# A change to a kernel

A Trainium2 kernel in Tile. Each change is traced through the code before it is run; then its result is given, and at the end why.

## The inputs

The reference program's inputs, by name, type and shape:

~~~text
x: float32 [8192, 32]
src: int32 [262144]
dst: int32 [262144]
edge_attr_32: float32 [262144, 32]
edge_attr_4: float32 [262144, 4]
edge_type_64: int32 [262144]
edge_weight: float32 [262144]
L0_gnn_weight: float32 [64, 32, 32]
L3_gnn_W1: float32 [32, 64]
L3_gnn_b1: float32 [64]
L3_gnn_W2: float32 [64, 256]
L3_gnn_b2: float32 [256]
L3_gnn_si_w0: float32 [8, 8]
L3_gnn_si_w1: float32 [8, 8]
~~~

## The kernel

This version passes the check below. Parts that the changes do not touch are left out, as marked.

~~~python
from contextlib import ExitStack
import numpy as np
import concourse.bacc as bacc
import concourse.bass as bass
import concourse.tile as tile
from concourse import mybir
from concourse._compat import with_exitstack
from concourse.bass_utils import run_bass_kernel_spmd
from concourse.masks import make_identity
FP = mybir.dt.float32
BF = mybir.dt.bfloat16
I32 = mybir.dt.int32
AF = mybir.ActivationFunctionType
OP = mybir.AluOpType
AX = mybir.AxisListType
PSUM = bass.MemoryType.PSUM
DRAM = bass.MemoryType.DRAM
P = 128
N = 8192
E = 262144
D = 32
R = 64
NB = N // P
EPS = 1e-5
ALPHA = 0.25
C110 = 1.0 / np.sqrt(3.0)
SI = 1.0 / np.sqrt(8.0)
TT = E // P
GT = 8
GG = TT // GT
WS = N // GG
WT = 32
LC = 8
NC = E // P
TG = 4
GE = TG * P
NPAD = NB * GE
NSLOT = E + NPAD
NG = NSLOT // GE
SG = 8
NSG = NG // SG
ST = SG * TG
NT = NSLOT // P
W = 40
BC = 16
CH = 64
CC = 512
NCC = P * D // CC
class Flow:
    def __init__(self, tc, engine, name):
        self.e, self.n, self.seen = engine, 0, {}
        self.sem = tc.alloc_semaphore(f"{name}_done")
    def after(self, *marks):
        for sem, n in filter(None, marks):
            if self.seen.get(id(sem), 0) < n:
                self.e.wait_ge(sem, n)
                self.seen[id(sem)] = n
        return self.e
    def mark(self, ins):
        ins.then_inc(self.sem, 1)
        self.n += 1
        self.seen_self = self.n
        return (self.sem, self.n)
class Landing:
    def __init__(self, tc, name):
        self.sem, self.n = tc.alloc_semaphore(name), 0
    def add(self, ins):
        ins.then_inc(self.sem, 16)
        self.n += 16
        return (self.sem, self.n)
    def mark(self):
        return (self.sem, self.n)
MS = 64
RG = 4
NU = N // 8
CB = 256
AW = 41200
@with_exitstack
def in_order(ctx: ExitStack, tc, x, a, w0, w1, b1, w2, si, keep):
    nc = tc.nc
    dram = ctx.enter_context(tc.tile_pool(name="fdram", bufs=1, space=DRAM))
    const = ctx.enter_context(tc.tile_pool(name="fconst", bufs=1))
    pool = ctx.enter_context(tc.tile_pool(name="fps", bufs=1, space=PSUM))
    m = {}
    m["ytab"] = dram.tile([N * R, D], FP, name="fytab")
    m["xtab"] = dram.tile([N, D], FP, name="fxtab")
    m["hist"] = dram.tile([GG + 4, 8, 16], FP, name="fhist")
    m["amat"] = dram.tile([P, NU * 512], FP, name="famat")
    m["cmat"] = dram.tile([P, NU * 512], BF, name="fcmat")
    def sb(name, shape, dt=FP):
        m[name] = const.tile(shape, dt, name="f_" + name)
# ... lines 92 to 104 left out
    m["bank"] = pool.tile([P, 8, 512], FP, name="bank")
    res = keep.tile([P, NB, D], FP, name="x_a")
    m["x_a"] = res
    bad = keep.tile([1, 1], I32, name="bad")
    with tc.tile_critical():
        raw_layers(tc, x, a, w0, w1, b1, w2, si, m, bad)
    return res, bad
def raw_layers(tc, x, a, w0, w1, b1, w2, si, m, bad):
    nc = tc.nc
    PE, V, A, G, S = (Flow(tc, e, n) for e, n in ((nc.tensor, "pe"), (nc.vector, "dve"), (nc.scalar, "act"),
# ... lines 115 to 120 left out
    class Carve:
        def __init__(self, at=0):
            self.at = at
        def __call__(self, *shape, dt=FP, parts=P):
# ... lines 125 to 130 left out
            assert self.at <= AW, self.at
            if len(shape) == 2:
                v = v.rearrange("p (a b) -> p a b", b=shape[1])
            elif len(shape) == 3:
                v = v.rearrange("p (a b c) -> p a b c", b=shape[1], c=shape[2])
            elif len(shape) == 4:
                v = v.rearrange("p (a b c d) -> p a b c d", b=shape[1], c=shape[2], d=shape[3])
            return v
    def load(q, sem, dest, source):
        return Landing(tc, sem).add(q.e.dma_start(dest, source))
    def now(f):
        return (f.sem, f.n)
    def own(f, ins):
        mk = f.mark(ins)
        f.after(mk)
        return mk
    cut = Carve()
    meta_l = cut(P, 32, dt=BF)
# ... lines 149 to 153 left out
    st_c = cut(2, 4, 2, 256, dt=BF)
    xg = cut(4, WT, D)
    oh = cut(2, 16, P)
    win = cut(GG, D)
# ... lines 158 to 184 left out
    x_in = load(A, "ld_xt", xT.rearrange("p j n -> p (j n)"), a["xT"])
    w_ld = Landing(tc, "ld_w0")
    for q in range(4):
        w_in = w_ld.add(S.e.dma_start(w0_s[q * D:(q + 1) * D, :], w0))
# ... lines 189 to 206 left out
    own(G, G.e.affine_select(out=mask, in_=mask, compare_op=OP.is_ge, fill=0.0, base=0,
                             pattern=[[-8, 16], [0, 16]], channel_multiplier=1))
# ... lines 209 to 224 left out
    def beginnings():
        V.after(dst_in, nxt_in, g2)
        own(V, V.e.tensor_tensor(nxt, dsti, nxt, op=OP.is_gt))
# ... lines 228 to 232 left out
        own(V, V.e.tensor_scalar(nxt, dsti, 4, None, op0=OP.arith_shift_right))
# ... lines 234 to 246 left out
        S.after(zm)
        h_ld = Landing(tc, "st_hist")
        for g in (0, GG + 2):
            h_ld.add(S.e.dma_start(hist[g:g + 2].rearrange("g h c -> (g h) c"), z[0:8, 0:32].rearrange("p (h c) -> p h c", c=16)))
# ... lines 251 to 280 left out
        S.after(hm)
        d_ld = Landing(tc, "ld_deg")
        for i in range(4):
            for h in range(2):
# ... lines 285 to 301 left out
        PE.after(vm, g3, *free)
        pm = PE.mark(PE.e.matmul(bank[:, 6, 0:1], upper, pre[:, f, 63:64], start=True, stop=True))
        V.after(pm)
        own(V, V.e.tensor_copy(small[:, 7:8], bank[:, 6, 0:1]))
        own(V, V.e.tensor_scalar(idx, pre[:, 1 - f, :], small[:, 7:8], None, op0=OP.add))
# ... lines 307 to 309 left out
        G.after(im)
        r_ld = Landing(tc, "ld_rec")
        for k in range(64):
            begun["rec"] = r_ld.add(indirect(rg[:, k].rearrange("p s f -> p (s f)"), a["rec"], idx[:, k:k + 1]))
        yield
        own(V, V.e.tensor_reduce(ok[:, 3:4], pre[:, f, :], AX.X, OP.max))
        own(V, V.e.tensor_scalar(ok[:, 0:1], ok[:, 0:1], float(P - 1), None, op0=OP.is_gt))
        own(V, V.e.tensor_scalar(ok[:, 1:2], ok[:, 1:2], 0.0, ok[:, 0:1], op0=OP.is_lt, op1=OP.max))
        own(V, V.e.tensor_scalar(ok[:, 2:3], ok[:, 2:3], 0.0, ok[:, 1:2], op0=OP.is_gt, op1=OP.max))
        om = V.mark(V.e.tensor_scalar(ok[:, 3:4], ok[:, 3:4], float(MS), ok[:, 2:3], op0=OP.is_gt, op1=OP.max))
        PE.after(om)
        pm = PE.mark(PE.e.matmul(bank[0:1, 6, 8:9], ok[:, 3:4], small[:, 1:2], start=True, stop=True))
        yield
        V.after(pm)
        own(V, V.e.tensor_copy(bad, bank[0:1, 6, 8:9]))
        V.after(src_in, row_in)
        begun["row"] = own(V, V.e.scalar_tensor_tensor(row, src, float(R), row, op0=OP.mult, op1=OP.add))
        yield
    def indirect(dest, table, ix):
        return G.e.indirect_dma_start(out=dest, out_offset=None, in_=table,
                                      in_offset=bass.IndirectOffsetOnAxis(ap=ix, axis=0))
    PE.after(x_in, w_in, g1, g3)
    y_ld = [Landing(tc, f"st_y{k}") for k in range(6)]
    freed = [None] * 6
    n = 0
    rest = beginnings()
    for j in range(NB // 4):
        for c in range(4):
            u = (4 * j + c) % 6
            ld = y_ld[u]
            A.after(ld.mark() if ld.n else None)
            V.after(ld.mark() if ld.n else None)
            for q in range(4):
                b = n % 6
                n += 1
                PE.after(freed[b])
                pm = PE.mark(PE.e.matmul(bank[:, b, :], xT[q * D:(q + 1) * D, j, :],
                                         w0_s[q * D:(q + 1) * D, c * 512:(c + 1) * 512], start=True, stop=True))
                Q = V if q == 1 else A
                Q.after(pm)
                o = ys[:, u, q, :]
                freed[b] = Q.mark(Q.e.tensor_copy(o, bank[:, b, :]) if Q is V else Q.e.activation(o, bank[:, b, :], AF.Copy))
            S.after(now(A), now(V))
            ld.add(S.e.dma_start(ytab[j * 4 * P * R:(j + 1) * 4 * P * R, :].rearrange(
                "(q p r) f -> p q (r f)", q=4, p=P)[:, :, c * 512:(c + 1) * 512], ys[:, u]))
            next(rest, None)
    for _ in rest:
        pass
    x_in = load(S, "ld_x", x_a, x.rearrange("(d p) f -> p d f", p=P))
    r0 = begun["row"]
    y_done = [ld.mark() for ld in y_ld]
    g_ld = [Landing(tc, f"gath{k}") for k in range(4)]
    state = {"n": 0}
    taken = [None] * 4
    def gathers(table, ix, s):
        k = state["n"] % 4
        state["n"] += 1
        G.after(taken[k])
        for t in range(WT):
            indirect(xg[:, k, t, :], table[:, :], ix[:, s * WT + t:s * WT + t + 1]).then_inc(g_ld[k].sem, 16)
        g_ld[k].n += 16 * WT
        return k, g_ld[k].mark()
    lnf, lns = m["lnf"], m["lns"]
    x_st = Landing(tc, "st_x")
    ln_last = [None]
    def normalize(l, c, acc, pm, x_in, x_out, x3=None):
        ds = slice(c * LC, (c + 1) * LC)
        y, yc, sq = (lnf[:, k].rearrange("p (d f) -> p d f", f=D) for k in range(3))
        V.after(pm, ln_last[0])
        read = own(V, V.e.tensor_add(y, acc.rearrange("p (d f) -> p d f", f=D), x_in[:, ds, :]))
        own(V, V.e.tensor_reduce(lns[:, 0], y, AX.X, OP.add))
        own(V, V.e.tensor_scalar(lns[:, 1], lns[:, 0], 1.0 / D, None, op0=OP.mult))
        vm = V.mark(V.e.tensor_sub(yc, y, lns[:, 1, :, None].to_broadcast([P, LC, D])))
        A.after(vm)
        V.after(A.mark(A.e.activation(sq, yc, AF.Square)))
        A.after(V.mark(V.e.tensor_reduce(lns[:, 2], sq, AX.X, OP.add)))
        V.after(A.mark(A.e.activation(lns[:, 0], lns[:, 2], AF.Sqrt, bias=eps, scale=1.0 / D)))
        own(V, V.e.reciprocal(lns[:, 3], lns[:, 0]))
        xo = x_out[:, ds, :]
        ln_last[0] = V.mark(V.e.tensor_tensor(xo, yc, lns[:, 3, :, None].to_broadcast([P, LC, D]), op=OP.mult))
        if x3 is not None:
            r1, r2 = y, sq
            V.after(ln_last[0])
            own(V, V.e.tensor_copy(x3[:, ds, 0:D], xo))
            own(V, V.e.tensor_sub(r1, xo, x3[:, ds, 0:D]))
            own(V, V.e.tensor_copy(x3[:, ds, D:2 * D], r1))
            own(V, V.e.tensor_sub(r2, r1, x3[:, ds, D:2 * D]))
            ln_last[0] = V.mark(V.e.tensor_copy(x3[:, ds, 2 * D:], r2))
        if l == 2:
            S.after(ln_last[0])
            x_st.add(S.e.dma_start(xtab.rearrange("(d p) f -> p d f", p=P)[:, ds, :], xo))
        return read
    def windows(c, acc, free):
        d0 = c * LC
        todo = []
        for j in [0, 1, 2, 3, -2, -1, 4]:
            lo, hi = 0, LC
            while 4 * (d0 + lo) + j < 0:
                lo += 1
            while 4 * (d0 + hi - 1) + j >= GG:
                hi -= 1
            if lo < hi:
                todo.append((j, lo, hi))
        wv = win.rearrange("p (d j) f -> p d j f", j=4)
        PE.after(*free)
        for n, (j, lo, hi) in enumerate(todo):
            g0 = 4 * (d0 + lo) + j
            ins = PE.e.matmul(acc[:, lo * D:hi * D].rearrange("p (d f) -> p d f", f=D),
                              shift[:, P - WS * j:2 * P - WS * j], wv[:, g0 // 4:g0 // 4 + hi - lo, g0 % 4, :],
                              start=(n == 0), stop=(n == len(todo) - 1))
        return PE.mark(ins)
    def ready(c):
        return min(GG, 4 * (LC * (c + 1) - 1) + 5)
    def one_hot(o, t, n):
        return V.e.tensor_tensor(o, iota[:, None, :].to_broadcast([P, n, P]),
                                 rel[:, t:t + n, None].to_broadcast([P, n, P]), op=OP.is_equal)
    def slots():
# ... lines 427 to 432 left out
        V.e.tensor_scalar(holdi, srci, 7, None, op0=OP.arith_shift_right)
        own(V, V.e.tensor_tensor(key, key, node[:, :, None].to_broadcast([P, 64, MS]), op=OP.subtract))
        own(V, V.e.tensor_scalar(key, key, 0.0, 1000.0, op0=OP.not_equal, op1=OP.mult))
        own(V, V.e.tensor_scalar(srci, srci, 127, None, op0=OP.bitwise_and))
# ... lines 437 to 442 left out
        for f, dest in ((0, meta_l), (1, meta_k), (2, meta_w)):
            for k4 in range(8):
# ... lines 445 to 447 left out
                for k in range(4):
                    kp = 4 * k4 + k
                    ins = PE.e.transpose(bank[:, 3 + b, k * P:(k + 1) * P],
                                         rg[:, 2 * kp:2 * kp + 2, :, f].rearrange("p h s -> p (h s)"), ident)
                pm = PE.mark(ins)
                A.after(pm)
                free[b] = A.mark(A.e.activation(dest[:, :, 4 * k4:4 * k4 + 4].rearrange("p n k -> p k n"),
                                                bank[:, 3 + b, :].rearrange("p (k n) -> p k n", n=P), AF.Copy))
        return now(A)
    oh_used = [None, None]
    bank_free = [None, None]
    st_ld = [Landing(tc, f"st_m{k}") for k in range(2)]
    w_up = [None]
    units = [0]
    def matrices(i):
        b, pp, k0 = i % 2, i // 2, 16 * (i % 2)
        WB = 24
# ... lines 465 to 475 left out
                                      w_ps[:, wo:wo + 16, None].to_broadcast([P, 16, 64]), op=OP.mult))
        PE.after(vm)
        for q in range(4):
            bk = 3 + 2 * (units[0] % 2)
            PE.after(bank_free[units[0] % 2])
            for j in range(4):
                for h in range(2):
                    hs_ = slice(64 * h, 64 * h + 64)
                    ins = PE.e.matmul(bank[:, bk + h, :].rearrange("p (c s j) -> p c s j", s=64, j=4)[:, :, :, j],
                                      oh_l[hs_, b, 4 * q + j, :], oh_k[hs_, b, 4 * q + j], start=True, stop=True)
            pm = PE.mark(ins)
            A.after(pm, st_ld[b].mark() if q == 0 and st_ld[b].n else None)
            A.e.activation(st_c[:, b, q], bank[:, bk:bk + 2, 0:256], AF.Copy)
            bank_free[units[0] % 2] = am = A.mark(A.e.activation(st_a[:, b, q], bank[:, bk:bk + 2, 256:512], AF.Copy))
            units[0] += 1
        oh_used[b] = pm
        S.after(am)
        st_ld[b].add(S.e.dma_start(amat[:, 2048 * i:2048 * (i + 1)], st_a[:, b].rearrange("p u h c -> p (u h c)")))
        st_ld[b].add(S.e.dma_start(cmat[:, 2048 * i:2048 * (i + 1)], st_c[:, b].rearrange("p u h c -> p (u h c)")))
    NS = TT // WT
    oh_free = [None, None]
    agg_free = [freed[0], freed[0]]
    acc_free = [None]
    G.after(r0, *y_done)
    V.after(*y_done)
    PE.after(*freed)
    FIRST = 2
    made = 0
    done = 0
    per = 512 // D
    for s in range(NS):
        if s == FIRST - 1:
            V.after(slots(), x_in)
        k, landed = gathers(ytab, row, s)
        g0 = s * WT // GT
        for h in range(2):
            V.after(oh_free[h])
            om = V.mark(one_hot(oh[:, h], s * WT + 16 * h, 16))
            PE.after(landed, om)
            for t in range(16):
                g = (s * WT + 16 * h + t) // GT
                bk = (g // per) % 2
                if t % GT == 0 and g % per == 0:
                    PE.after(agg_free[bk])
                c = g % per
                ins = PE.e.matmul(bank[:, bk, c * D:(c + 1) * D], oh[:, h, t, :], xg[:, k, 16 * h + t, :],
                                  start=(t % GT == 0), stop=(t % GT == GT - 1))
            oh_free[h] = pm = PE.mark(ins)
        taken[k] = pm
        g += 1
        if g % per == 0:
            A.after(pm)
            agg_free[bk] = am = A.mark(A.e.activation(win[:, g - per:g, :].rearrange("p g f -> p (g f)"),
                                                      bank[:, bk, :], AF.Copy))
            while done < NB // LC and ready(done) <= g:
                pm = windows(done, bank[:, 2, 0:LC * D], (acc_free[0], am))
                acc_free[0] = normalize(0, done, bank[:, 2, 0:LC * D], pm, x_a, x_b)
                done += 1
        if s >= FIRST:
            upto = min(CB, (s - FIRST + 1) * CB // (NS - FIRST - 1))
            while made < upto:
                matrices(made)
                made += 1
    stored = [ld.mark() for ld in st_ld]
    cut = Carve()
    buf = [cut(16384), cut(16384)]
    x3 = cut(NB, 3 * D, dt=BF)
    sums = cut(2, 512)
    end = (now(PE), now(V), now(A), *stored)
    S.after(*end)
    V.after(now(PE), now(A))
    A.after(now(PE), now(V))
    buf_free = [None, None]
    m_ld = [Landing(tc, f"ld_m{k}") for k in range(2)]
    seq = [(1, c) for c in range(32)] + [(2, c) for c in range(16)]
    land = {}
    def bring(n):
        if n < len(seq):
            l, c = seq[n]
            b = n % 2
            S.after(buf_free[b])
            if l == 1:
                land[n] = m_ld[b].add(S.e.dma_start(buf[b], amat[:, c * 16384:(c + 1) * 16384]))
            else:
                land[n] = m_ld[b].add(S.e.dma_start(buf[b].bitcast(BF), cmat[:, c * 32768:(c + 1) * 32768]))
    bring(0)
    bring(1)
# ... lines 563 to 568 left out
    def turn(l, c, n, am):
# ... lines 570 to 574 left out
        for d in range(nb):
            ins = PE.e.matmul(bank[:, 2 + o, (d0 + d) * D:(d0 + d + 1) * D], sums[0:kk, n % 2, d * P:(d + 1) * P],
                              stack[0:kk, :], start=True, stop=True)
        sum_free[n % 2] = pm = PE.mark(ins)
        if d0 + nb == LC:
            out_free[o] = normalize(l, c * nb // LC, bank[:, 2 + o, 0:LC * D], pm, x_b if l == 1 else x_a,
                                    x_a if l == 1 else x_b, x3 if l == 1 else None)
            outs[0] += 1
    for n, (l, c) in enumerate(seq):
        b = n % 2
        nn = 256 if l == 1 else 512
        if n == 32:
            turn(*pend)
            pend = None
            PE.after(ln_last[0])
        PE.after(land[n], sum_bank[b])
        mv = (buf[b] if l == 1 else buf[b].bitcast(BF)).rearrange("p (u h s j) -> p s u h j", h=2, s=64, j=4)
        for s in range(64):
            if l == 1:
                q = s % 4
                ins = PE.e.matmul(bank[q * D:(q + 1) * D, b, 0:256].rearrange("p (u h j) -> p u h j", h=2, j=4),
                                  x_b[:, s, :], mv[:, s], start=(s < 4), stop=(s >= 60), tile_position=(0, q * D))
            else:
                ins = PE.e.matmul(bank[0:96, b, 0:512].rearrange("p (u h j) -> p u h j", h=2, j=4),
                                  x3[:, s, :], mv[:, s], start=(s == 0), stop=(s == 63))
        buf_free[b] = pm = PE.mark(ins)
        bring(n + 2)
        kk = 128 if l == 1 else 96
        A.after(pm, sum_free[b])
        sum_bank[b] = am = A.mark(A.e.activation(
            sums[0:kk, b, 0:nn].rearrange("p (u j h) -> p u h j", h=2, j=4),
            bank[0:kk, b, 0:nn].rearrange("p (u h j) -> p u h j", h=2, j=4), AF.Copy))
        if pend:
            turn(*pend)
        pend = (l, c, n, am)
    turn(*pend)
    cut = Carve()
    xg = cut(4, WT, D)
    win = cut(GG, D)
    free = [now(PE), now(V), now(A)]
    taken[:] = [None] * 4
    G.after(*free)
    w1_s = cut(64)
    b1_s = cut(1)
    w2_s = cut(256)
    hs = cut(3, 512)
    si_s, sis = cut(P), cut(P)
    z = cut(NB, D)
    zx = cut(2, P)
    ef = cut(3, 2, 512)
    sh = cut(3, WT, 4)
    a0 = cut(2, WT, 16)
    vs = cut(WT, 8, 3)
    a1 = cut(WT, 8)
    vm = cut(2, WT, 3, 8)
    MW = 344
    NP, NO = 5, 5
    p = cut(NP, 4, MW)
    pr = cut(2, 4, 64)
    red = cut(2, 4, 8)
    oh = cut(NO, 4, P)
    r1 = cut(24)
    S.after(*free)
    V.after(*free)
    c_ld = Landing(tc, "ld_c")
    for q in range(4):
        c_ld.add(S.e.dma_start(w1_s[q * D:(q + 1) * D, :], w1))
    c_ld.add(S.e.dma_start(b1_s[0:64], b1))
    c_ld.add(S.e.dma_start(w2_s[0:65], w2))
    zm = V.mark(V.e.memset(si_s, 0.0))
    for k in range(3):
        hm = V.mark(V.e.memset(hs[64:65, k], 1.0))
    S.after(zm)
    for q in range(4):
        c_in = c_ld.add(S.e.dma_start(si_s[q * D:(q + 1) * D, q * D:(q + 1) * D], si))
    e_ld = [Landing(tc, f"ld_ef{k}") for k in range(3)]
    s_ld = [Landing(tc, f"ld_sh{k}") for k in range(3)]
    ef_free, sh_free = [None] * 3, [None] * 3
    NQ = TT // 4
    G.after(x_st.mark())
    batch = {}
    def fetch(s):
        k = s % 3
        S.after(ef_free[k], sh_free[k])
        e_in = e_ld[k].add(S.e.dma_start(ef[:, k], a["ea32"][:, 2 * s:2 * s + 2, :]))
        s_in = s_ld[k].add(S.e.dma_start(sh[:, k].rearrange("p t c -> p (t c)"),
                                         a["ea4"][:, 4 * s * WT:4 * (s + 1) * WT]))
        batch[s] = dict(e=e_in, s=s_in)
    def factors(s):
        k, landed = gathers(xtab, src, s)
        b = batch[s]
        b["xg"] = k
        shv = sh[:, s % 3]
        u = s % 2
        V.after(b["s"])
        sm = V.mark(V.e.tensor_scalar(shv, shv, ALPHA, None, op0=OP.mult))
        V.after(landed, sm)
        xv = xg[:, k]
        v = xv[:, :, 8:].rearrange("p t (i m) -> p t i m", m=3)
        vmk = V.mark(V.e.tensor_tensor(vs, v, shv[:, :, None, 1:4].to_broadcast([P, WT, 8, 3]), op=OP.mult))
        V.e.tensor_tensor(a0[:, u, :, 0:8], xv[:, :, 0:8], shv[:, :, 0:1].to_broadcast([P, WT, 8]), op=OP.mult)
        V.e.tensor_tensor(vm[:, u].rearrange("p t m i -> p t i m"), v,
                          shv[:, :, None, 0:1].to_broadcast([P, WT, 8, 3]), op=OP.mult)
        V.after(vmk)
        rm = V.mark(V.e.tensor_reduce(a1, vs, AX.X, OP.add))
        V.after(rm)
        b["f"] = V.mark(V.e.tensor_scalar(a0[:, u, :, 8:16], a1, float(C110), None, op0=OP.mult))
    V.after(c_in)
    V.after(V.mark(V.e.tensor_scalar(sis, si_s, float(SI), None, op0=OP.mult)))
    fetch(0)
    fetch(1)
    fetch(2)
    PE.after(*free)
    A.after(*free)
    sv = (V.sem, V.n)
    zf = [None, None]
    for j in range(NB // 4):
        xv = x_b[:, 4 * j:4 * j + 4, :].rearrange("p d f -> p (d f)")
        u = j % 2
        PE.after(zf[u])
        tm = PE.mark(PE.e.transpose(bank[:, 3 + u, 0:P], xv, ident))
        A.after(tm)
        am = A.mark(A.e.activation(zx[:, u], bank[:, 3 + u, 0:P], AF.Copy))
        PE.after(am, sv)
        pm = PE.mark(PE.e.matmul(bank[:, 5 + u, 0:P], zx[:, u], sis, start=True, stop=True))
        V.after(pm)
        zf[u] = zm = V.mark(V.e.tensor_add(z[:, 4 * j:4 * j + 4, :].rearrange("p d f -> p (d f)"),
                                           bank[:, 5 + u, 0:P], xv))
    PE.after(*zf)
    A.after(c_in, hm)
    h_free = zm
    w_free = [zm, zm]
    agg_free = [zm, zm]
    quad = {}
    w_mark = {}
    nxt = [0]
    done = 0
    def w_bank():
        k = nxt[0] % 2
        nxt[0] += 1
        return k, bank[:, 3 + 2 * k:5 + 2 * k, :].rearrange("p b (h c) -> p (b h) c", c=256)
    def hidden(q):
        s, r = q // 8, q % 4
        k = s % 3
        PE.after(batch[s]["e"], quad.get(q - 1, {}).get("h", h_free))
        pm = PE.mark(PE.e.matmul(bank[0:64, 2, :], w1_s[r * D:(r + 1) * D, :],
                                 ef[r * D:(r + 1) * D, k, (q % 8) // 4, :], start=True, stop=True))
        if q % 8 == 7:
            ef_free[k] = pm
        A.after(pm, quad.get(q - 3, {}).get("w"))
        quad[q] = dict(h=A.mark(A.e.activation(hs[0:64, q % 3], bank[0:64, 2, :], AF.Relu, bias=b1_s[0:64])))
    factors(0)
    PE.after(c_in)
    hidden(0)
    for q in range(NQ + 4):
# ... lines 730 to 739 left out
        if 0 <= c < NQ:
            g = c // 2
            PE.after(quad[c + 2]["v"], agg_free[g % 2] if c % 2 == 0 else None)
            for t in range(4):
                ins = PE.e.matmul(bank[:, g % 2, 0:MW], oh[:, c % NO, t, :], p[:, c % NP, t, :],
                                  start=(c % 2 == 0 and t == 0), stop=(c % 2 == 1 and t == 3))
            quad[c]["a"] = PE.mark(ins)
        prev = (V.sem, V.n)
        if q % 8 == 6 and q // 8 + 1 < NS:
            s = q // 8 + 1
            factors(s)
        V.after(prev)
        if q < NQ:
            V.after(batch[q // 8]["f"])
        V.after(quad.get(q - NP, {}).get("a"))
        ins = None
        if 0 <= q - 2 < NQ:
            c = q - 2
            ins = V.e.tensor_tensor(p[:, c % NP, :, 320:344].rearrange("p t (o m) -> p t o m", m=3),
                                    red[:, c % 2, :, :, None].to_broadcast([P, 4, 8, 3]),
                                    sh[:, (c // 8) % 3, (c % 8) * 4:(c % 8) * 4 + 4, None, 1:4].to_broadcast([P, 4, 8, 3]),
                                    op=OP.mult)
        if 0 <= q - 1 < NQ:
            ins = V.e.tensor_reduce(red[:, (q - 1) % 2], pr[:, (q - 1) % 2].rearrange("p t (o i) -> p t o i", i=8),
                                    AX.X, OP.add)
        if q < NQ:
            k, wp = quad[q]["k"]
            s, u = q // 8, (q // 8) % 2
            qs = slice((q % 8) * 4, (q % 8) * 4 + 4)
            pq = p[:, q % NP]
            V.after(quad[q]["w"])
            V.e.tensor_tensor(pr[:, q % 2].rearrange("p t (o i) -> p t o i", i=8),
                              wp[:, :, 128:192].rearrange("p t (o i) -> p t o i", i=8),
                              xg[:, batch[s]["xg"], qs, None, 0:8].to_broadcast([P, 4, 8, 8]), op=OP.mult)
            V.e.tensor_tensor(pq[:, :, 0:128].rearrange("p t (o k) -> p t o k", k=16),
                              wp[:, :, 0:128].rearrange("p t (o k) -> p t o k", k=16),
                              a0[:, u, qs, None, :].to_broadcast([P, 4, 8, 16]), op=OP.mult)
            for mm in range(3):
                V.e.tensor_tensor(pq[:, :, 128 + 64 * mm:192 + 64 * mm].rearrange("p t (o i) -> p t o i", i=8),
                                  wp[:, :, 192:256].rearrange("p t (o i) -> p t o i", i=8),
                                  vm[:, u, qs, mm, None, :].to_broadcast([P, 4, 8, 8]), op=OP.mult)
            ins = one_hot(oh[:, q % NO], 4 * q, 4)
        if ins is not None:
            d = V.mark(ins)
            if q < NQ + 2:
                quad.setdefault(q, {})["v"] = d
            if q < NQ:
                w_free[k] = d
                if q % 8 == 7:
                    taken[batch[s]["xg"]] = d
            if 0 <= q - 2 < NQ and (q - 2) % 8 == 7:
                s = (q - 2) // 8
                sh_free[s % 3] = d
                if s + 3 < NS:
                    fetch(s + 3)
        c = q - 3
        if 0 <= c < NQ and c % 2 == 1:
            g = c // 2
            V.after(quad[c]["a"])
            V.e.tensor_reduce(win[:, g, 0:8], bank[:, g % 2, 0:128].rearrange("p (o k) -> p o k", k=16), AX.X, OP.add)
            rm = V.mark(V.e.tensor_reduce(r1, bank[:, g % 2, 128:320].rearrange("p (mo i) -> p mo i", i=8), AX.X, OP.add))
            V.after(rm)
            gm = V.mark(V.e.tensor_tensor(win[:, g, 8:].rearrange("p (o m) -> p o m", m=3),
                                          bank[:, g % 2, 320:344].rearrange("p (o m) -> p o m", m=3),
                                          r1.rearrange("p (m o) -> p o m", o=8), op=OP.add))
            agg_free[g % 2] = gm
            while done < NB // LC and ready(done) <= g + 1:
                k, wp = w_bank()
                acc = bank[:, 3 + 2 * k, 0:LC * D]
                w_free[k] = normalize(3, done, acc, windows(done, acc, (w_free[k], gm)), z, x_a)
                done += 1
@with_exitstack
def any_order(ctx: ExitStack, tc, x, src, dst, ea32, ea4, et, ew, w0, w1, b1, w2, si, out):
    nc = tc.nc
    V, A, G, T = nc.vector, nc.scalar, nc.gpsimd, nc.tensor
    dram = ctx.enter_context(tc.tile_pool(name="dram", bufs=1, space=DRAM))
    const = ctx.enter_context(tc.tile_pool(name="const", bufs=1))
    recs = dram.tile([NSLOT, W], FP, name="recs")
    ytab = dram.tile([N * R, D], FP, name="ytab")
    xtabs = [dram.tile([N, D], FP, name=f"xtab{i}") for i in range(3)]
    parts = [dram.tile([NG, P, D], FP, name=f"parts{i}") for i in range(4)]
    ident = const.tile([P, P], FP, name="ident")
    make_identity(nc, ident)
    iota_n = const.tile([P, P], FP, name="iota_n")
    G.iota(iota_n, pattern=[[1, P]], base=0, channel_multiplier=0, allow_small_or_imprecise_dtypes=True)
    iota_p = const.tile([P, 1], FP, name="iota_p")
    G.iota(iota_p, pattern=[[0, 1]], base=0, channel_multiplier=1, allow_small_or_imprecise_dtypes=True)
    eps = const.tile([P, 1], FP, name="eps")
    V.memset(eps, EPS)
    ones_f = const.tile([P, P], FP, name="ones_f")
    V.memset(ones_f, 1.0)
    gsel = const.tile([P, 5, NB], FP, name="gsel")
    with ExitStack() as ph:
        big = ph.enter_context(tc.tile_pool(name="big", bufs=1))
        wk = ph.enter_context(tc.tile_pool(name="wk", bufs=2))
        rp = ph.enter_context(tc.tile_pool(name="rp", bufs=3))
        ps = ph.enter_context(tc.tile_pool(name="ps", bufs=1, space=PSUM))
        dst_i = big.tile([P, NC], I32, name="dst_i")
        nc.sync.dma_start(dst_i, dst.rearrange("(p c) -> p c", p=P))
        src_i = big.tile([P, NC], I32, name="src_i")
        A.dma_start(src_i, src.rearrange("(p c) -> p c", p=P))
        et_i = big.tile([P, NC], I32, name="et_i")
        A.dma_start(et_i, et.rearrange("(p c) -> p c", p=P))
        ew_s = big.tile([P, NC], FP, name="ew_s")
        nc.sync.dma_start(ew_s, ew.rearrange("(p c) -> p c", p=P))
        bk_i = big.tile([P, NC], I32, name="bk_i")
        V.tensor_scalar(bk_i, dst_i, 7, None, op0=OP.arith_shift_right)
        bk = big.tile([P, NC], BF, name="bk")
        V.tensor_copy(bk, bk_i)
        lo_i = big.tile([P, NC], I32, name="lo_i")
        V.tensor_scalar(lo_i, dst_i, 127, None, op0=OP.bitwise_and)
        cnt = big.tile([P, NB], FP, name="cnt")
        for b in range(NB):
            eq = wk.tile([P, NC], BF, name="eq")
            V.tensor_scalar(eq, bk, float(b), None, op0=OP.is_equal, op1=OP.add, accum_out=cnt[:, b:b + 1])
        upper = big.tile([P, P], FP, name="upper")
        V.tensor_scalar(upper, iota_n, iota_p, None, op0=OP.is_gt)
        upper_b = big.tile([P, P], BF, name="upper_b")
        V.tensor_copy(upper_b, upper)
        ones_b = big.tile([P, P], BF, name="ones_b")
        V.memset(ones_b, 1.0)
        def groups_of(shape, n, name):
            i = big.tile(shape, I32, name=name + "_i")
            V.tensor_scalar(i, n, float(GE - 1), None, op0=OP.add)
            j = big.tile(shape, I32, name=name + "_j")
            V.tensor_scalar(j, i, GE.bit_length() - 1, None, op0=OP.arith_shift_right)
            f = big.tile(shape, FP, name=name)
            V.tensor_copy(f, j)
            return f
        nb_ps = ps.tile([NB, P], FP, name="pa")
        T.matmul(nb_ps, cnt, ones_f, start=True, stop=True)
        pg = groups_of([NB, P], nb_ps, "pg")
        gs_ps = ps.tile([P, NB], FP, name="pa")
        T.matmul(gs_ps, pg, upper[:NB, :NB], start=True, stop=True)
        gstart = big.tile([P, NB], FP, name="gstart")
        V.tensor_copy(gstart, gs_ps)
        ge_ps = ps.tile([P, NB], FP, name="pa")
        T.matmul(ge_ps, pg, ident[:NB, :NB], start=True, stop=True)
        gend = big.tile([P, NB], FP, name="gend")
        V.tensor_add(gend, gstart, ge_ps)
        gid = big.tile([P, 5], FP, name="gid")
        G.iota(gid, pattern=[[P, 5]], base=0, channel_multiplier=1, allow_small_or_imprecise_dtypes=True)
        for c in range(5):
            lt = big.tile([P, NB], FP, name="lt")
            V.tensor_scalar(lt, gend, gid[:, c:c + 1], None, op0=OP.is_gt)
            V.scalar_tensor_tensor(gsel[:, c, :], gstart, gid[:, c:c + 1], lt, op0=OP.is_le, op1=OP.mult)
        nn_ps = ps.tile([P, 1], FP, name="pa")
        cnt2 = big.tile([P, NB, 2], FP, name="cnt2")
        V.tensor_copy(cnt2, cnt[:, :, None].to_broadcast([P, NB, 2]))
        T.matmul(nn_ps, cnt2.rearrange("p b h -> p (b h)"), ones_f[:, :1], start=True, stop=True)
        pn = big.tile([P, 2], FP, name="pn")
# ... lines 891 to 893 left out
        half = big.tile([P, NB, 2], FP, name="half")
        G.iota(half, pattern=[[2, NB], [0, 2]], base=0, channel_multiplier=0, allow_small_or_imprecise_dtypes=True)
        par_i = big.tile([P, 1], I32, name="par_i")
        G.iota(par_i, pattern=[[0, 1]], base=0, channel_multiplier=1)
        par_j = big.tile([P, 1], I32, name="par_j")
        V.tensor_scalar(par_j, par_i, 1, None, op0=OP.bitwise_and)
        par = big.tile([P, 1], FP, name="par")
        V.tensor_copy(par, par_j)
        even = big.tile([P, 1], FP, name="even")
        V.tensor_scalar(even, par, -1.0, 1.0, op0=OP.mult, op1=OP.add)
        m2 = big.tile([P, P], FP, name="m2")
        V.tensor_scalar(m2, half.rearrange("p b h -> p (b h)"), iota_p, even, op0=OP.is_gt, op1=OP.mult)
        pre_ps = ps.tile([P, 2], FP, name="pa")
        T.matmul(pre_ps, m2, pn, start=True, stop=True)
        pre = big.tile([P, 2], FP, name="pre")
        V.tensor_copy(pre, pre_ps)
        tot_ps = ps.tile([P, 1], FP, name="pa")
        T.matmul(tot_ps, even.to_broadcast([P, P]), pn[:, 0:1], start=True, stop=True)
        sc = big.tile([P, 8], FP, name="sc")
# ... lines 913 to 915 left out
        bix = big.tile([P, 1], FP, name="bix")
# ... lines 917 to 919 left out
        V.tensor_scalar(s_(4), s_(3), float(GE), s_(2), op0=OP.mult, op1=OP.add)
# ... lines 921 to 923 left out
        jv = big.tile([P, half_ge], FP, name="jv")
        G.iota(jv, pattern=[[1, half_ge]], base=0, channel_multiplier=0, allow_small_or_imprecise_dtypes=True)
        V.tensor_scalar(s_(7), par, float(half_ge), None, op0=OP.mult)
        jw = big.tile([P, half_ge], FP, name="jw")
        V.tensor_scalar(jw, jv, s_(7), None, op0=OP.add)
        used = big.tile([P, half_ge], FP, name="used")
        V.tensor_scalar(used, jw, s_(1), s_(6), op0=OP.is_lt, op1=OP.mult)
        ppos = big.tile([P, half_ge], I32, name="ppos")
        V.scalar_tensor_tensor(ppos, jw, s_(5), used, op0=OP.add, op1=OP.add)
        prec = big.tile([P, W], FP, name="prec")
        V.memset(prec, 0.0)
        V.memset(prec[:, 2:3], float(P))
        def scatter(pos, rec):
            st = G.indirect_dma_start(
                out=recs[:, :], out_offset=bass.IndirectOffsetOnAxis(ap=pos, axis=0), in_=rec, in_offset=None)
            tc.declare_no_dep(st.ins, group="recs", reason="each edge has a row of its own")
            tc.add_to_no_dep_group("recs", st.ins)
        iota_b = big.tile([P, NB, BC], BF, name="iota_b")
        G.iota(iota_b, pattern=[[1, NB], [0, BC]], base=0, channel_multiplier=0, allow_small_or_imprecise_dtypes=True)
        before = big.tile([P, BC, BC], BF, name="before")
        V.tensor_tensor(before, iota_n[:, :BC, None].to_broadcast([P, BC, BC]),
                        iota_n[:, None, :BC].to_broadcast([P, BC, BC]), op=OP.is_gt)
        w0_s = big.tile([D, R * D], FP, name="w0_s")
        nc.sync.dma_start(w0_s, w0)
        x_t = big.tile([P, NB, D], FP, name="x_t")
        A.dma_start(x_t, x.rearrange("(j p) d -> p j d", p=P))
        def table(j):
            tp = ps.tile([D, P], FP, name="pt")
            T.transpose(tp, x_t[:, j, :], ident)
            xT = wk.tile([D, P], FP, name="xT")
            A.activation(xT, tp, AF.Copy)
            yp = ps.tile([P, R * D], FP, name="py")
            for k in range(4):
                T.matmul(yp[:, k * 512:(k + 1) * 512], xT, w0_s[:, k * 512:(k + 1) * 512], start=True, stop=True)
            ys = wk.tile([P, R * D], FP, name="ys")
            A.activation(ys, yp, AF.Copy)
            nc.sync.dma_start(ytab[j * P * R:(j + 1) * P * R, :].rearrange("(p r) d -> p (r d)", p=P), ys)
        run = wk.tile([P, NB], FP, name="run")
        V.tensor_scalar(run, gstart, float(GE), None, op0=OP.mult)
        ea32_v = ea32.rearrange("(p c) d -> p c d", p=P)
        ea4_v = ea4.rearrange("(p c) d -> p c d", p=P)
        for ch in range(NC // CH):
            cs = slice(ch * CH, (ch + 1) * CH)
            e32 = rp.tile([P, CH, D], FP, name="e32", bufs=2)
            nc.sync.dma_start(e32, ea32_v[:, cs, :])
            e4 = rp.tile([P, CH, 4], FP, name="e4", bufs=2)
            A.dma_start(e4, ea4_v[:, cs, :])
            rec = rp.tile([P, CH, W], FP, name="rec")
# ... lines 972 to 979 left out
            pw = wk.tile([P, nk, BC, BC], BF, name="pw")
# ... lines 981 to 985 left out
            pos = wk.tile([P, nk, BC], FP, name="pos")
            V.tensor_reduce(pos, pw, AX.X, OP.add)
            sel = wk.tile([P, nk, BC], FP, name="sel")
            for k in range(nk):
                oh = wk.tile([P, NB, BC], BF, name="oh")
                V.tensor_tensor(oh, iota_b, bkc[:, k, None, :].to_broadcast([P, NB, BC]), op=OP.is_equal)
                s = wk.tile([P, NB], BF, name="s")
                with nc.allow_low_precision(reason="whole numbers up to 16"):
                    V.tensor_reduce(s, oh, AX.X, OP.add)
                pp = ps.tile([P, 2, NB], FP, name="pp", bufs=2)
                T.matmul(pp[:, 0], upper_b, s, start=True, stop=True)
                T.matmul(pp[:, 1], ones_b, s, start=True, stop=True)
                base = wk.tile([P, NB], FP, name="base")
                V.tensor_add(base, run, pp[:, 0])
                nrun = wk.tile([P, NB], FP, name="run")
                V.tensor_add(nrun, run, pp[:, 1])
                run = nrun
                pr = wk.tile([P, NB, BC], FP, name="pr")
                V.tensor_tensor(pr, oh, base[:, :, None].to_broadcast([P, NB, BC]), op=OP.mult)
                V.tensor_reduce(sel[:, k], pr.rearrange("p b c -> p c b"), AX.X, OP.add)
            posi = wk.tile([P, CH], I32, name="posi", bufs=3)
# ... lines 1007 to 1009 left out
            for k in range(2):
                table(2 * ch + k)
        for k in range(half_ge):
            scatter(ppos[:, k:k + 1], prec)
    keep = ctx.enter_context(tc.tile_pool(name="keep", bufs=1))
    meta = keep.tile([P, NT, 4], FP, name="meta")
    xa = keep.tile([NB, P * D], FP, name="xa")
    xb = keep.tile([NB, P * D], FP, name="xb")
    nc.sync.dma_start(xa, x.rearrange("(b n) d -> b (n d)", b=NB))
    recs_v = recs.rearrange("(g p t) w -> p g (t w)", p=P, t=TG)
    def gather(dest, table, idx):
        G.indirect_dma_start(out=dest, out_offset=None, in_=table,
                             in_offset=bass.IndirectOffsetOnAxis(ap=idx, axis=0))
    def layer(l, table, x_in, x_out):
        with ExitStack() as ph:
            sb = ph.enter_context(tc.tile_pool(name=f"sb{l}", bufs=2))
            pst = ph.enter_context(tc.tile_pool(name=f"ps{l}", bufs=1, space=PSUM))
            if l == 3:
                w1_s = sb.tile([P, TG, 64], FP, name="w1_s", bufs=1)
# ... lines 1029 to 1031 left out
                b1_s = sb.tile([64, 1], FP, name="b1_s", bufs=1)
                nc.sync.dma_start(b1_s, b1)
                w2_s = sb.tile([65, 256], FP, name="w2_s", bufs=1)
                nc.sync.dma_start(w2_s, w2)
                hts = []
                for k in range(3):
                    h = sb.tile([65, TG, P], FP, name=f"h{k}", bufs=1)
                    V.memset(h[64:65], 1.0)
                    hts.append(h)
            for g in range(NSG):
                ts = slice(g * ST, (g + 1) * ST)
                gs = slice(g * SG, (g + 1) * SG)
                if l in (0, 3):
                    rc = sb.tile([P, ST, W], FP, name="rc", bufs=3)
# ... lines 1046 to 1048 left out
                idx = sb.tile([P, ST], I32, name="idx", bufs=3)
                V.tensor_copy(idx, meta[:, ts, 1 if l == 0 else 0])
                xg = sb.tile([P, ST, D], FP, name="xg", bufs=3)
                for t in range(ST):
                    gather(xg[:, t, :], table[:, :], idx[:, t:t + 1])
                if l == 1:
                    msg = sb.tile([P, ST, D], FP, name="msg")
                    V.tensor_tensor(msg, xg, meta[:, ts, 3:4].to_broadcast([P, ST, D]), op=OP.mult)
                elif l == 3:
                    msg = edge_products(sb, pst, g, rc, xg, w1_s, b1_s, w2_s, hts)
                else:
                    msg = xg
                agg = pst.tile([P, SG, D], FP, name="agg", bufs=2)
                for q in range(SG):
                    oh = sb.tile([P, TG, P], FP, name="oh", bufs=4)
# ... lines 1064 to 1068 left out
                ag = sb.tile([P, SG, D], FP, name="ag")
                A.activation(ag, agg, AF.Copy)
                A.dma_start(parts[l][gs].rearrange("g n d -> n g d"), ag)
        with ExitStack() as ph:
            sb = ph.enter_context(tc.tile_pool(name=f"ln{l}", bufs=2))
            pst = ph.enter_context(tc.tile_pool(name=f"lnps{l}", bufs=2, space=PSUM))
            pv = parts[l].rearrange("g n d -> g (n d)")
            if l == 3:
                si_s = sb.tile([P, P], FP, name="si_s", bufs=1)
# ... lines 1078 to 1080 left out
                sis = sb.tile([P, P], FP, name="sis", bufs=1)
                V.tensor_scalar(sis, si_s, float(SI), None, op0=OP.mult)
            for c in range(NCC):
                cs = slice(c * CC, (c + 1) * CC)
                nn = CC // D
                pt = sb.tile([P, 5, CC], FP, name="pt")
                nc.sync.dma_start(pt[:, 0:4, :], pv[0:4 * P, cs].rearrange("(a p) f -> p a f", p=P))
                A.dma_start(pt[0:NG - 4 * P, 4, :], pv[4 * P:, cs])
                acc = pst.tile([NB, CC], FP, name="acc")
# ... lines 1090 to 1092 left out
                y = sb.tile([NB, nn, D], FP, name="y")
                yf = y.rearrange("b n d -> b (n d)")
                V.tensor_add(yf, acc, x_in[:, cs])
                if l == 3:
                    xt_p = pst.tile([P, 4, NB], FP, name="xt_p")
                    for q in range(4):
                        T.transpose(xt_p[:, q, :], x_in[:, c * CC + q * P:c * CC + (q + 1) * P], ident[:NB, :NB])
                    xt = sb.tile([P, 4, NB], FP, name="xt")
                    A.activation(xt, xt_p, AF.Copy)
                    sip = pst.tile([NB, CC], FP, name="sip")
# ... lines 1103 to 1105 left out
                st = sb.tile([NB, 4, nn], FP, name="st")
                V.tensor_reduce(st[:, 0], y, AX.X, OP.add)
                V.tensor_scalar(st[:, 1], st[:, 0], 1.0 / D, None, op0=OP.mult)
                yc = sb.tile([NB, nn, D], FP, name="yc")
                V.tensor_sub(yc, y, st[:, 1, :, None].to_broadcast([NB, nn, D]))
                sq = sb.tile([NB, nn, D], FP, name="sq")
                A.activation(sq, yc, AF.Square)
                V.tensor_reduce(st[:, 2], sq, AX.X, OP.add)
                sd = sb.tile([NB, nn], FP, name="sd")
# ... lines 1115 to 1120 left out
    def edge_products(sb, pst, g, rc, xg, w1_s, b1_s, w2_s, hts):
        sh = sb.tile([P, ST, 4], FP, name="sh")
        V.tensor_scalar(sh, rc[:, :, 4:8], ALPHA, None, op0=OP.mult)
        shc = sb.tile([P, ST, 3], FP, name="shc")
        V.tensor_scalar(shc, rc[:, :, 5:8], float(ALPHA * C110), None, op0=OP.mult)
        v = xg[:, :, 8:].rearrange("p t (i m) -> p t i m", m=3)
        a0 = sb.tile([P, ST, 16], FP, name="a0")
        V.tensor_tensor(a0[:, :, 0:8], xg[:, :, 0:8], sh[:, :, 0:1].to_broadcast([P, ST, 8]), op=OP.mult)
        vs = sb.tile([P, ST, 8, 3], FP, name="vs")
        V.tensor_tensor(vs, v, shc[:, :, None, :].to_broadcast([P, ST, 8, 3]), op=OP.mult)
        V.tensor_reduce(a0[:, :, 8:16], vs, AX.X, OP.add)
        vm = sb.tile([P, ST, 3, 8], FP, name="vm")
        V.tensor_tensor(vm.rearrange("p t m i -> p t (m i)").rearrange("p t (m i) -> p t i m", i=8), v,
                        sh[:, :, None, 0:1].to_broadcast([P, ST, 8, 3]), op=OP.mult)
        msg = sb.tile([P, ST, D], FP, name="msg")
        red = sb.tile([P, ST, 4, 8], FP, name="red")
        ea = sb.tile([P, ST * D], FP, name="ea")
        A.activation(ea.rearrange("p (t f) -> p t f", f=D), rc[:, :, 8:], AF.Copy)
        for q in range(SG):
            qs = slice(q * TG, (q + 1) * TG)
            ef_p = pst.tile([P, P], FP, name="ef_p")
            T.transpose(ef_p, ea[:, q * P:(q + 1) * P], ident)
            ef = sb.tile([P, P], FP, name="ef")
            A.activation(ef, ef_p, AF.Copy)
            h_p = pst.tile([64, TG, P], FP, name="h_p")
            for t in range(TG):
                T.matmul(h_p[:, t, :], w1_s[:, t, :], ef, start=True, stop=True)
            h = hts[(g * SG + q) % len(hts)]
            A.activation(h[0:64], h_p, AF.Relu, bias=b1_s)
            w_p = pst.tile([P, TG, 256], FP, name="w_p", bufs=2)
            for t in range(TG):
                T.matmul(w_p[:, t, :], h[:, t, :], w2_s, start=True, stop=True)
            p0 = sb.tile([P, TG, 8, 16], FP, name="p0")
# ... lines 1154 to 1156 left out
            p1 = sb.tile([P, TG, 4, 64], FP, name="p1")
            V.tensor_tensor(p1[:, :, 0].rearrange("p t (o i) -> p t o i", i=8),
                            w_p[:, :, 128:192].rearrange("p t (o i) -> p t o i", i=8),
                            xg[:, qs, None, 0:8].to_broadcast([P, TG, 8, 8]), op=OP.mult)
            for m in range(3):
                V.tensor_tensor(p1[:, :, 1 + m].rearrange("p t (o i) -> p t o i", i=8),
# ... lines 1163 to 1165 left out
        tm = sb.tile([P, ST, 8, 3], FP, name="tm")
        V.tensor_tensor(tm, red[:, :, 0, :, None].to_broadcast([P, ST, 8, 3]),
                        sh[:, :, None, 1:4].to_broadcast([P, ST, 8, 3]), op=OP.mult)
        V.tensor_tensor(msg[:, :, 8:].rearrange("p t (o m) -> p t o m", m=3), tm,
                        red[:, :, 1:4, :].rearrange("p t m o -> p t o m"), op=OP.add)
        return msg
    layer(0, ytab, xa, xb)
    layer(1, xtabs[0], xb, xa)
# ... lines 1174 to 1176 left out
def gnn_kernel(ctx: ExitStack, tc, x, src, dst, ea32, ea4, et, ew, w0, w1, b1, w2, si, laid, out):
    nc = tc.nc
    keep = ctx.enter_context(tc.tile_pool(name="result", bufs=1))
    res, bad = in_order(tc, x, laid, w0, w1, b1, w2, si, keep)
    n_bad = nc.values_load(bad[0:1, 0:1], min_val=0, max_val=P)
    with tc.If(n_bad == 0) as fits:
        nc.sync.dma_start(out.rearrange("(d p) f -> p d f", p=P), res)
    with fits.Else():
        any_order(tc, x, src, dst, ea32, ea4, et, ew, w0, w1, b1, w2, si, out)
def kernel(**inputs):
# ... lines 1187 to 1202 left out
    laid = {k: arrays[k].reshape(TT, P).T for k in ("src", "dst", "et")}
    laid["nxt"] = np.append(arrays["dst"][1:], arrays["dst"][-1:]).reshape(TT, P).T
    laid["xT"] = arrays["x"].reshape(NB // 4, 4, P, D).transpose(1, 3, 0, 2).reshape(P, N // 4)
    rec = np.stack([arrays["src"], arrays["dst"], arrays["ew"].view(np.int32)], axis=1)
    rec = np.concatenate([rec, np.tile(np.array([0, N, 0], np.int32), (MS, 1))]).view(np.float32).reshape(-1, RG * 3)
# ... lines 1208 to 1213 left out
    args = [nc.dram_tensor(k, v.shape, mybir.dt.from_np(v.dtype), kind="ExternalInput").ap()
            for k, v in arrays.items()]
    more = {k[5:]: nc.dram_tensor(k, v.shape, mybir.dt.from_np(v.dtype), kind="ExternalInput").ap()
            for k, v in laid.items()}
    out = nc.dram_tensor("out_x", (N, D), FP, kind="ExternalOutput").ap()
    with tile.TileContext(nc) as tc:
        gnn_kernel(tc, *args, more, out)
    r = run_bass_kernel_spmd(nc, [arrays | laid], core_ids=[0])
    return r.results[0]["out_x"]
~~~

## The check

Each version is built for the chip and then run in the instruction-level simulator with its race detector on. The run must end, and the outputs must be finite and agree with the reference within bounds. A version can fail by a data race, a semaphore race, a deadlock, NaN or inf, wrong values, a read of memory that it has not written, or a refusal by the build. The simulator fills memory that was never written with NaN and refuses most reads of bytes that still belong to an earlier tile. Tile gives a tile its slot at its first write; tiles of one tag take their slots in the order in which the code first writes them, while other ready work may be reordered; a deadlock over slots is found when the kernel is built.

## Change 1, to the kernel above

~~~diff
--- before.py
+++ after.py
@@ -358,17 +358,26 @@
     x_in = load(S, "ld_x", x_a, x.rearrange("(d p) f -> p d f", p=P))
     r0 = begun["row"]
     y_done = [ld.mark() for ld in y_ld]
-    g_ld = [Landing(tc, f"gath{k}") for k in range(4)]
+    TP = 8
+    g_ld = [[Landing(tc, f"gath{k}_{n}") for n in range(WT // TP)] for k in range(4)]
+    LAG = 2
+    under_way = []
     state = {"n": 0}
-    taken = [None] * 4
+    taken = [[None] * (WT // TP) for _ in range(4)]
     def gathers(table, ix, s):
         k = state["n"] % 4
         state["n"] += 1
-        G.after(taken[k])
         for t in range(WT):
-            indirect(xg[:, k, t, :], table[:, :], ix[:, s * WT + t:s * WT + t + 1]).then_inc(g_ld[k].sem, 16)
-        g_ld[k].n += 16 * WT
-        return k, g_ld[k].mark()
+            ld = g_ld[k][t // TP]
+            if t % TP == 0:
+                G.after(taken[k][t // TP])
+                if len(under_way) >= LAG:
+                    G.after(under_way[-LAG])
+            indirect(xg[:, k, t, :], table[:, :], ix[:, s * WT + t:s * WT + t + 1]).then_inc(ld.sem, 16)
+            ld.n += 16
+            if t % TP == TP - 1:
+                under_way.append(ld.mark())
+        return k, under_way[-(WT // TP):]
     lnf, lns = m["lnf"], m["lns"]
     x_st = Landing(tc, "st_x")
     ln_last = [None]
@@ -511,7 +520,7 @@
         for h in range(2):
             V.after(oh_free[h])
             om = V.mark(one_hot(oh[:, h], s * WT + 16 * h, 16))
-            PE.after(landed, om)
+            PE.after(*landed[2 * h:2 * h + 2], om)
             for t in range(16):
                 g = (s * WT + 16 * h + t) // GT
                 bk = (g // per) % 2
@@ -520,8 +529,9 @@
                 c = g % per
                 ins = PE.e.matmul(bank[:, bk, c * D:(c + 1) * D], oh[:, h, t, :], xg[:, k, 16 * h + t, :],
                                   start=(t % GT == 0), stop=(t % GT == GT - 1))
-            oh_free[h] = pm = PE.mark(ins)
-        taken[k] = pm
+                if t % TP == TP - 1:
+                    pm = taken[k][(16 * h + t) // TP] = PE.mark(ins)
+            oh_free[h] = pm
         g += 1
         if g % per == 0:
             A.after(pm)
@@ -612,7 +622,7 @@
     xg = cut(4, WT, D)
     win = cut(GG, D)
     free = [now(PE), now(V), now(A)]
-    taken[:] = [None] * 4
+    taken[:] = [[None] * (WT // TP) for _ in range(4)]
     G.after(*free)
     w1_s = cut(64)
     b1_s = cut(1)
@@ -668,7 +678,7 @@
         u = s % 2
         V.after(b["s"])
         sm = V.mark(V.e.tensor_scalar(shv, shv, ALPHA, None, op0=OP.mult))
-        V.after(landed, sm)
+        V.after(*landed, sm)
         xv = xg[:, k]
         v = xv[:, :, 8:].rearrange("p t (i m) -> p t i m", m=3)
         vmk = V.mark(V.e.tensor_tensor(vs, v, shv[:, :, None, 1:4].to_broadcast([P, WT, 8, 3]), op=OP.mult))
@@ -785,8 +795,8 @@
                 quad.setdefault(q, {})["v"] = d
             if q < NQ:
                 w_free[k] = d
-                if q % 8 == 7:
-                    taken[batch[s]["xg"]] = d
+                if 4 * (q + 1) % TP == 0:
+                    taken[batch[s]["xg"]][4 * (q % 8) // TP] = d
             if 0 <= q - 2 < NQ and (q - 2) % 8 == 7:
                 s = (q - 2) // 8
                 sh_free[s % 3] = d
~~~

### Trace

1. The diff, hunk by hunk.
- Hunk 1: `g_ld` grows from 4 semaphores to 16, `gath{k}_{n}`, one per 8 tiles of `xg[:, k]`. `taken` becomes 4×4. `gathers` waits per piece on `taken[k][n]` and on `under_way[-LAG]`, and returns four marks.
- Hunk 2: in layer 0, PE waits for `landed[2h:2h+2]` instead of the whole batch.
- Hunk 3: `PE.mark` is set at t = 7 and t = 15 of each half and stored in `taken[k][0..3]`; `oh_free[h] = pm`.
- Hunk 4: `taken` is reset in the 4×4 shape before layer 3.
- Hunk 5: `factors` waits on `*landed`.
- Hunk 6: in layer 3, `taken[xg][n]` is set at every odd q.
No SBUF or PSUM space is added, and no operand changes.

2. Semaphore count. Twelve more are allocated. Printed allocations: 5 Flow, ld_xt, ld_w0, st_hist, ld_deg, ld_rec, 6 st_y, ld_x, 16 gath, st_x, 2 st_m, 2 ld_m, ld_c, 3 ld_ef, 3 ld_sh, which is 45. The Trainium skill, "Trainium Architecture — The Big Picture", gives 256 per core. Further allocations in the set-up are left out. The printed total is far from the limit.

3. Semaphore values in `gathers`. WT = 32, TP = 8, so there are four pieces, each with 8 DMAs × 16 = 128. NS = 2048/32 = 64 batches, 16 per slot k in each layer.
- s = 0, k = 0: the marks are (gath0_0,128) … (gath0_3,128). `under_way[-4:]` is exactly these four.
- s = 4, k = 0: the marks are 256.
- s = 63, k = 3: the marks are 2048.
- Layer 3 continues with `state["n"]` = 64, k = 0, marks 2176, and ends at 4096, below the old 16·32·32 = 16384.
The Trainium skill, "DMA: Bandwidth & Descriptors", warns that DMAs in flight on one semaphore can fill each other's count, and that only the full count means all data landed. Every wait here is for the full total issued on that semaphore so far, never a partial one.

4. Can round r+1 increments on `gath{k}_{n}` meet a round r wait? The waiters are PE (layer 0), V (layer 3) and G (LAG).
- PE: piece n of batch s+4 is issued after `G.after(taken[k][n])`. That mark is on the matmul at tile 8n+7, which follows `PE.after(*landed[2 * h:2 * h + 2], om)` with h = n//2. PE's wait has passed by then.
- G: the piece with global index i is waited for at the start of piece i+2; its semaphore is reused at piece i+16, later in G's own stream.
- V: treated in step 8.
The suspicion closes at `G.after(taken[k][t // TP])`.

5. Can LAG deadlock? Piece 0 and piece 1 have `len(under_way)` 0 and 1, so no wait. Piece 2 waits for `under_way[-2]`, piece 0; piece 4 (s = 1, n = 0) waits for piece 2. Each target was issued earlier by G and depends only on DMA completion. At the start of layer 3 `under_way` holds 256 entries, and `[-2]` is (gath3_2, 2048), already landed. No cycle is formed.

6. Layer 0, read after write on `xg`. For h = 0 the matmuls read `xg[:, k, 0..15]`, pieces 0 and 1, and wait on `landed[0:2]`. For h = 1 they read tiles 16..31 and wait on `landed[2:4]`. While h = 0 runs, DMAs write tiles 16..31, which are disjoint bytes. Each read has its landing.

7. Layer 0, write after read and the other uses of `pm`. Index `(16 * h + t) // TP` gives 0, 1, 2, 3 at (h,t) = (0,7), (0,15), (1,7), (1,15). The mark on tile 8n+7 has to cover tiles 8n..8n+6; the Trainium skill, "PSUM — Partial Sum Buffer", states that matmuls start and complete in program order. `gathers` for s+4 is traced after batch s filled `taken[k]`, so the entries are current; for s = 0..3 they are None and `filter(None, marks)` drops them, with `G.after(r0, *y_done)` standing ahead. At t = 15 `pm` is the last matmul of the half, as before, so `oh_free[h]` and `A.after(pm)` keep their meaning. The removed `taken[k] = pm` is replaced piece by piece. Each matmul carries one increment only. PE's count rises by 128 and all marks come from `self.n`.

8. Layer 3, readers of `xg[:, k]`. In `factors(s)`, V waits for all four marks, then reads the whole slot three times (`vs`, `a0`, `vm`). Afterwards quad q reads `xg[:, batch[s]["xg"], qs, None, 0:8]`, tiles 4(q%8)..4(q%8)+3. The condition `4 * (q + 1) % TP == 0` parses as (4(q+1)) % 8 and holds for odd q. The index 4(q%8)//8 gives q%8 = 1→0, 3→1, 5→2, 7→3. Piece n is read by quads 2n and 2n+1, and `d` is taken at quad 2n+1, on the `one_hot` that follows the read. At this point `s` is q//8, set by `s, u = q // 8, (q // 8) % 2` after the `factors` branch, and the reassignment `s = (q - 2) // 8` comes later. V's landing wait in `factors(s)` precedes every such `d`, which closes the V case of step 4.

9. Does `d` cover the unmarked reads? The `pr` read of quad 2n+1 and the `a0`, `vm` reads in `factors` carry no mark of their own; they precede `d` on V's queue, which the PSUM page cited in step 7 calls a strict FIFO, without a statement on completion order. For quad 2n there is a semaphore edge: `prev = (V.sem, V.n)` and `V.after(prev)` at q = 2n+1 wait for quad 2n's last mark. For `factors`, `V.after(vmk)`, `V.after(rm)` and `V.after(batch[q // 8]["f"])` lie between the reads and quad 0. The relation between the `pr` read and `d` within one quad is not altered by the diff; only its frequency is. In addition, the overwriting gather is that of batch s+4, traced at q = 8(s+3)+6, and it waits on a mark that V sets five instructions after that read.

10. Staleness of `taken` in layer 3. `factors(0)` precedes the loop; `factors(s+1)` is traced at q = 8s+6. Batches 0..3 see None, guarded by `G.after(*free)` and `G.after(x_st.mark())`. Batch 4 at q = 30 uses k = 0, filled at q = 1, 3, 5, 7. Batch 63 at q = 502 uses k = 3, filled by batch 59 at q = 473..479. All four entries exist in time. G waits only on V marks traced earlier than the V wait for its landing, so this adds no cycle. Lines 730 to 739 and parts of `slots`, `matrices`, `turn` are left out; the printed lines show no other use of `taken`, `g_ld` or `landed`.

11. Weighing. No fault was followed to a failure. The riskiest new access is the gather into piece n of `xg[:, k]` while later pieces of that slot may still be read; it is closed by `G.after(taken[k][t // TP])`, with disjoint tiles per piece and a semaphore per piece. A lesser risk is a limit on semaphores or an unseen use of `taken`. The forecast is that the version passes.

Verdict before the run: it passes the check (chance of passing: 90 in 100).

### Result

The version passed the check. It also gave the right result on a Trainium2 chip.

## Why change 1 passed

A near version failed with a semaphore race:

~~~text
SemaphoreRace: Pool (I-2009) waits for semaphore $121 gath0 >= 16, which can be met by Pool (I-1985) (incremented it to 16) and also by Pool (I-2006) (incremented it to 128): on hardware the wait may pass after either.
~~~

From that version to this one (the hunks that bear on the fault; 5 others are left out):

~~~diff
--- before.py
+++ after.py
@@ -359,20 +359,24 @@
     r0 = begun["row"]
     y_done = [ld.mark() for ld in y_ld]
-    g_ld = [Landing(tc, f"gath{k}") for k in range(4)]
-    LAG = 8
+    TP = 8
+    g_ld = [[Landing(tc, f"gath{k}_{n}") for n in range(WT // TP)] for k in range(4)]
+    LAG = 2
     under_way = []
     state = {"n": 0}
-    taken = [None] * 4
+    taken = [[None] * (WT // TP) for _ in range(4)]
     def gathers(table, ix, s):
         k = state["n"] % 4
         state["n"] += 1
-        G.after(taken[k])
         for t in range(WT):
-            if t % 4 == 0 and len(under_way) >= LAG:
-                G.after(under_way[-LAG])
-            indirect(xg[:, k, t, :], table[:, :], ix[:, s * WT + t:s * WT + t + 1]).then_inc(g_ld[k].sem, 16)
-            g_ld[k].n += 16
-            under_way.append(g_ld[k].mark())
-        return k, g_ld[k].mark()
+            ld = g_ld[k][t // TP]
+            if t % TP == 0:
+                G.after(taken[k][t // TP])
+                if len(under_way) >= LAG:
+                    G.after(under_way[-LAG])
+            indirect(xg[:, k, t, :], table[:, :], ix[:, s * WT + t:s * WT + t + 1]).then_inc(ld.sem, 16)
+            ld.n += 16
+            if t % TP == TP - 1:
+                under_way.append(ld.mark())
+        return k, under_way[-(WT // TP):]
     lnf, lns = m["lnf"], m["lns"]
     x_st = Landing(tc, "st_x")
~~~

The fragile place is the new throttle `G.after(under_way[-LAG])`, a wait by Pool on its own gathers. The DMA page cited in step 3 states the rule: DMAs in flight on one semaphore fill each other's count, so only the full total means landed.

The near version appended a mark after every gather on one semaphore per slot. At t = 8 of the first batch, `under_way[-8]` was (gath0, 16) with eight gathers issued, 8 × 16 = 128. The message shows this: I-2009 waits for `gath0 >= 16`, met by I-1985 (to 16) or I-2006 (to 128), the counts of the first and the eighth gather. The message refuses such a wait even where it only paces the queue; harm on a chip from it is not run.

This version takes `ld = g_ld[k][t // TP]` and appends `ld.mark()` only `if t % TP == TP - 1`. Each wait asks for 128 per round, all that was issued on that semaphore. The next increments on it come 16 pieces later, behind `G.after(taken[k][t // TP])` and behind Pool's own wait two pieces on; for the first four batches of layer 3, where `taken` is reset to None, `G.after(*free)` takes the place of `taken`. The original kernel shared one semaphore among 32 gathers safely, since `g_ld[k].mark()` was taken after all 32.

The trace in hindsight. The forecast was right. Steps 3 and 4 decided it: every wait is for the full total, and reuse is held back by `taken`. Step 7's "PE's count rises by 128" is right (64 batches of layer 0 × 2 added marks); the marks 128, 2048, 2176, 4096 and the 45 semaphores recount correctly. One phrase is inexact: step 8 says V reads the whole slot three times, but each read spans all 32 tiles and only part of the columns (`a0` takes `0:8`, `vs` and `vm` take `8:`). The conclusion of step 8 stands. Step 9 left completion order on V unstated and leaned partly on the unchanged code; steps 2 and 10 rested on left-out lines. The pass settles the semaphore limit and any unseen use of `taken`, and the race detector accepted `d` as covering the `pr` read.

To carry over. When a wait is added on DMAs still in flight, as a throttle or a per-piece landing, check that each increment on that semaphore which the wait does not count is ordered after the wait or after the increments that it counts. A wait for the full total issued at that point, with the next increments ordered behind every waiter, meets this.
